# A change to a kernel

A Trainium2 kernel in raw Bass. Each change is traced through the code before it is run; then its result is given, and at the end why.

## The inputs

From the reference program:

~~~python
kernel_name = 'mk_recurrent_d1_jaxref_r4_cfdb0b'
_drawn_inputs = setup_inputs
def setup_inputs(seed: int=0):
    np.random.seed(seed)
    _w = jnp.asarray
    def _L0_attn_setup():
        import jax, jax.numpy as jnp
        import numpy as np
        B, T, D, H = (4, 512, 256, 16)
        HD = D // H
        def l2_norm(x, eps=1e-12):
            return x / jnp.maximum(jnp.linalg.norm(x, axis=-1, keepdims=True), eps)
        key = jax.random.key(seed)
        ks = jax.random.split(key, 11)
        std = 0.02
        w = lambda k, shape: jax.random.normal(k, shape, jnp.float32) * std
        return dict(x=jax.random.normal(ks[0], (B, T, D), jnp.float32), Wq=w(ks[1], (D, D)), Wk=w(ks[2], (D, D)), Wv=w(ks[3], (D, D)), Wgamma=w(ks[4], (D, H)), Wf1=w(ks[5], (D, HD)), Wf2=w(ks[6], (HD, D)), Wog1=w(ks[7], (D, HD)), Wog2=w(ks[8], (HD, D)), norm_w=jnp.ones((D,), jnp.float32), Wo=w(ks[9], (D, D)))
    _L0_attn_in = _L0_attn_setup()
    def _L0_ffn_setup():
        import jax, jax.numpy as jnp
        import numpy as np
        B, S, D = (2, 512, 256)
        E, K, DFF = (8, 2, 4 * 256)
        EPS_GATE = 1e-08
        EPS_LN = 1e-05
        key = jax.random.key(seed)
        ks = jax.random.split(key, 4)
        scaled = lambda k, shape, fan: jax.random.normal(k, shape, jnp.float32) / np.sqrt(fan).astype(np.float32)
        return {'x': jax.random.normal(ks[0], (B, S, D), jnp.float32), 'Wg': scaled(ks[1], (D, E), D), 'bg': jnp.zeros((E,), jnp.float32), 'W1': scaled(ks[2], (E, D, DFF), D), 'b1': jnp.zeros((E, DFF), jnp.float32), 'W2': scaled(ks[3], (E, DFF, D), DFF), 'b2': jnp.zeros((E, D), jnp.float32), 'gamma': jnp.ones((D,), jnp.float32), 'beta': jnp.zeros((D,), jnp.float32)}
    _L0_ffn_in = _L0_ffn_setup()
    _d = {'L0_attn_x': _L0_attn_in['x'], 'L0_attn_Wq': _L0_attn_in['Wq'], 'L0_attn_Wk': _L0_attn_in['Wk'], 'L0_attn_Wv': _L0_attn_in['Wv'], 'L0_attn_Wgamma': _L0_attn_in['Wgamma'], 'L0_attn_Wf1': _L0_attn_in['Wf1'], 'L0_attn_Wf2': _L0_attn_in['Wf2'], 'L0_attn_Wog1': _L0_attn_in['Wog1'], 'L0_attn_Wog2': _L0_attn_in['Wog2'], 'L0_attn_norm_w': _L0_attn_in['norm_w'], 'L0_attn_Wo': _L0_attn_in['Wo'], 'L0_ffn_Wg': _L0_ffn_in['Wg'], 'L0_ffn_bg': _L0_ffn_in['bg'], 'L0_ffn_W1': _L0_ffn_in['W1'], 'L0_ffn_b1': _L0_ffn_in['b1'], 'L0_ffn_W2': _L0_ffn_in['W2'], 'L0_ffn_b2': _L0_ffn_in['b2'], 'L0_ffn_gamma': _L0_ffn_in['gamma'], 'L0_ffn_beta': _L0_ffn_in['beta']}
    _x0 = _d['L0_attn_x']
    _d['L0_attn_x'] = jax.random.normal(jax.random.fold_in(jax.random.key(seed), 1), (8, 512, 256), dtype=_x0.dtype)
    del _x0
    return _d
def setup_inputs(seed=0):
    import zlib
    import numpy as np
    out = dict(_drawn_inputs(seed))
    spreads = {'L0_attn_norm_w': (1.0, 0.2),
     'L0_ffn_bg': (0.0, 0.1),
     'L0_ffn_b1': (0.0, 0.365),
     'L0_ffn_b2': (0.0, 0.1),
     'L0_ffn_gamma': (1.0, 0.2),
     'L0_ffn_beta': (0.0, 0.404)}
    factors = {'L0_attn_Wgamma': 8.0,
     'L0_attn_Wf1': 8.0,
     'L0_attn_Wf2': 8.0,
     'L0_attn_Wog1': 8.0,
     'L0_attn_Wog2': 8.0}
    for name, (base, spread) in spreads.items():
        noise = np.random.default_rng([zlib.crc32(name.encode()), seed]).standard_normal(out[name].shape)
        drawn = base * np.exp(spread * noise) if base else spread * noise
        out[name] = jnp.asarray(drawn.astype(out[name].dtype))
    for name, factor in factors.items():
        out[name] = (out[name] * factor).astype(out[name].dtype)
    return out
~~~

## The kernel

This version passes the check below. Parts that the changes do not touch are left out, as marked.

~~~python
from contextlib import ExitStack
import concourse.bass as bass
from concourse import mybir
F32 = mybir.dt.float32
ALU = mybir.AluOpType
ACT = mybir.ActivationFunctionType
AX = mybir.AxisListType
P = 128
B, T, D = 8, 512, 256
H, HD = 16, 16
E, DFF = 8, 1024
KC = D // P
FC = DFF // P
NT = B * T // P
# ... lines 15 to 17 left out
MT = 256
MH = MT // P
NM = (2 * B * T - E) // MT + E
RING = 16
NP = RING // 2
NCH = T // RING
ROW = HD + 1
CHAIN = 9
EPS = 1e-5
ZR = 3
ZP = P
ZN = NM * MT // (ZP * ZR)
RS = 4
OB = 6
SL = 4
FR = 16
# ... lines 34 to 39 stand in the diff
GM = 4
YR = 3
SR = 4
RB = 3
GATED = 3
SHARED = 7
LAND0, LAND_STEP = 390.0, 15.9
PAIR_STEP = 3.83
def build(nc, x, wq, wk, wv, wgamma, wf1, wf2, wog1, wog2, norm_w, wo,
          wg, bg, w1, b1, w2, b2, gamma, beta, out):
    ctx = ExitStack()
    with ctx:
# ... lines 52 to 55 left out
        def sem(name):
            return ctx.enter_context(nc.semaphore(name))
        rec_d = nc.dram_tensor("rec_d", [NCH, RING, B, H, REC], F32, kind="Internal").ap()
# ... lines 59 to 61 left out
        x_acc = sb("x_acc", [P, NT, XW])
        ident = sb("ident", [P, P])
        tri = sb("tri", [P, P])
        ones = sb("ones", [P, P])
# ... lines 66 to 70 left out
        wo_sb = sb("wo_sb", [P, KC, D])
# ... lines 72 to 81 left out
        stats = sb("stats", [P, NT, 6])
        nmean = sb("nmean", [P, NT])
        var = sb("var", [P, NT])
        rstd = sb("rstd", [P, NT])
        shift = sb("shift", [P, NT])
        lt = sb("lt", [P, 3, 8])
        neghalf = sb("neghalf", [P, NT])
# ... lines 89 to 93 left out
        xTs = [xT2[:, n, :, :] for n in range(2)]
        t1 = [sb(f"t1_{n}", [2 * HD, P]) for n in range(2)]
        work = sb("work", [P, 32 * D])
# ... lines 97 to 129 left out
        gT = sb("gT", [P, 2, KC, 2 * P])
        o4 = YR * 2 * GM * D
        yab = wts[:, 0:o4].rearrange("p (r c g d) -> p r c g d", r=YR, c=2, g=GM)
        yn = wts[:, o4:o4 + 2 * GM * D].rearrange("p (u d) -> p u d", u=2 * GM)
        rbh = sb("rbh", [P, RB, RING, REC])
        state = sb("state", [P, SR, HD, HD])
        prod_a = sb("prod_a", [P, NP, 3, HD, ROW])
# ... lines 137 to 139 left out
        cross = sb("cross", [P, 2, NP, HD])
        pair = sb("pair", [P, 2, NP])
        obh = sb("obh", [P, OB, RING, HD])
        psA = [ps(f"psA{n}", [P, 512]) for n in range(2)]
        psB = [ps(f"psB{n}", [P, 512]) for n in range(2)]
# ... lines 145 to 159 stand in the diff
        s_pool0 = sem("s_pool0")
        s_id = sem("s_id")
        s_st = sem("s_st")
# ... lines 163 to 208 left out
        s_hb = sem("s_hb")
        s_y = sem("s_y")
        s_ys = sem("s_ys")
# ... lines 212 to 218 left out
        s_yl = [sem(f"s_yl{n}") for n in range(YR)]
        s_yab = sem("s_yab")
# ... lines 221 to 223 left out
        s_g2 = sem("s_g2")
        s_rb = [sem(f"s_rb{n}") for n in range(RB)]
# ... lines 226 to 232 left out
        s_og = sem("s_og")
        s_od = [sem(f"s_od{n}") for n in range(OB)]
        s_fl = [sem(f"s_fl{n}") for n in range(SL)]
# ... lines 236 to 244 stand in the diff
        s_sgm = sem("s_sgm")
        s_xl = [sem(f"s_xl{n}") for n in range(SL)]
        s_res = sem("s_res")
        s_out = [sem(f"s_out{n}") for n in range(SL)]
# ... lines 249 to 255 left out
        xs_v = xs_d.rearrange("(t s p) d -> t p s d", s=MH, p=P)
        y_v = y_d[0:2 * NT * P, :].rearrange("(c g n p) d -> c g p n d", c=2, n=GM, p=P)
# ... lines 258 to 269 left out
        def prepared(c):
            return 8 * min(c + 1, SHARED + 1) + (c >= SHARED) + 3 * max(0, c - SHARED)
        def shared(g):
            return g // NP >= SHARED
# ... lines 274 to 279 stand in the diff
            n, u = g % NP, g // NP % RB
            wide = [P, 2, HD, HD]
            rows = rbh[:, u, 2 * n:2 * n + 2, :].rearrange("p j c -> p (j c)")[:, F_:2 * REC - F_ + 2 * A_]
# ... lines 283 to 285 left out
        def read_left(eng, g):
            n, u = (g - 1) % NP, (g - 1) // NP % RB
            eng.tensor_tensor(prod_q[:, g % SR, 0, :, 0:HD], state[:, g % SR, :, :],
                              over_v(rbh[:, u, 2 * n + 1, Q_:Q_ + HD]), ALU.mult).then_inc(s_q, 1)
        def read_found(eng, g):
            n, u = g % NP, g // NP % RB
            eng.tensor_tensor(prod_q[:, g % SR, 1, :, 0:HD], state[:, g % SR, :, :],
                              over_v(rbh[:, u, 2 * n, Q_:Q_ + HD]), ALU.mult).then_inc(s_q, 1)
        def read_both(eng, g):
            n, u = g % NP, g // NP % RB
# ... lines 296 to 300 left out
        def _(sp):
            def load_x(g):
                for n in range(*STATS[g]):
                    sp.dma_start(x_acc[:, n, 0:D], x_v[n]).then_inc(s_x[g], 16)
# ... lines 305 to 309 left out
            for w, lo, hi in ((wv, 0, D), (wgamma, D, D + H), (wg, D + H, D + H + E)):
                sp.dma_start(w_vgg[:, :, lo:hi], w.rearrange("(c p) n -> p c n", p=P)).then_inc(s_w, 16)
# ... lines 312 to 317 left out
            sp.dma_start(wo_sb[:, :, :], wo.rearrange("(c p) n -> p c n", p=P)).then_inc(s_c, 16)
# ... lines 319 to 337 left out
            def next_chunk(c):
                sp.wait_ge(s_og, c + 1)
                sp.wait_ge(s_recd[(c + RB) % RS], 16 * ((c + RB) // RS + 1))
# ... lines 341 to 356 left out
            for u in range(2):
                sp.wait_ge(s_yd[u], 16 * MH * ((NM + 1 - u) // 2))
            def fetch(n):
                sp.wait_ge(s_od[n % OB], 16 * (n // OB + 1))
                if n >= FR:
                    sp.wait_ge(s_oT, n - FR + 1)
                if n >= SL:
                    sp.wait_ge(s_fb, n - SL + 1)
                sp.dma_start(f_on[:, n % FR, :], o_r[n]).then_inc(s_fl[n % SL], 16)
            def fetch_x(n):
                if n >= SL:
                    sp.wait_ge(s_out[n % SL], 16 * (n // SL))
                sp.dma_start(fx[:, n % SL, :], x_v[n]).then_inc(s_xl[n % SL], 16)
            def store(n):
                sp.wait_ge(s_res, n + 1)
# ... lines 372 to 395 stand in the diff
        @block.gpsimd
        def _(pool):
            pool.memset(w_up[:, :], 0.0).then_inc(s_pool0, 1)
            pool.memset(zero[:, :], 0.0).then_inc(s_pool0, 1)
            pool.iota(x_acc[:, :, D + 1], [[P, NT]], base=0, channel_multiplier=1,
# ... lines 401 to 404 left out
            pool.memset(ident[:, :], 0.0).then_inc(s_id, 1)
            pool.memset(tri[:, :], 1.0).then_inc(s_id, 1)
            pool.memset(ones[:, :], 1.0).then_inc(s_id, 1)
            pool.memset(neghalf[:, :], -0.5).then_inc(s_id, 1)
# ... lines 409 to 416 left out
            def scales(g):
                lo, hi = STATS[g]
                pool.wait_ge(s_var, g + 1)
                pool.tensor_tensor(rstd[:, lo:hi], var[:, lo:hi], neghalf[:, lo:hi], ALU.pow).then_inc(s_pr, 1)
                pool.wait_ge(s_pr, g + 1)
                pool.tensor_tensor(shift[:, lo:hi], nmean[:, lo:hi], rstd[:, lo:hi], ALU.mult).then_inc(s_rstd, hi - lo)
            def factors(n, u, first, last):
# ... lines 424 to 432 left out
                pool.tensor_tensor(rinv[:, u, :], ssm[:, u, :], neghalf[:, 0:H], ALU.pow).then_inc(s_ng, 1)
# ... lines 434 to 446 left out
            def scatter(n, c):
                pool.indirect_dma_start(xs_d, bass.IndirectOffsetOnAxis(idx[:, 2 * n + c:2 * n + c + 1], 0),
                                        x_acc[:, n, :], None).then_inc(s_sc, 16)
# ... lines 450 to 452 left out
            pool.tensor_copy(x_acc[:, :, D], gs[:, 4, :]).then_inc(s_idx, 1)
            pool.tensor_scalar(x_acc[:, :, D + 1], x_acc[:, :, D + 1], float(NT * P), None, ALU.add).then_inc(s_idx, 1)
# ... lines 455 to 458 left out
            def number(t):
                v = t % 2
                pool.wait_ge(s_xg[v], 16 * (t // 2 + 1))
                if t >= 2:
                    pool.wait_ge(s_yd[v], 16 * MH * (t // 2))
                pool.tensor_copy(ids[:, v, :], xg[v][:, :, D + 1]).then_inc(s_ids, 1)
            def land(t, q):
                v = t % 2
                pool.wait_ge(s_ids, t + 1)
                if t >= 1:
                    pool.wait_ge(s_yd[1 - v], 16 * MH * ((t + 1) // 2))
                if t >= 2:
                    pool.wait_ge(s_yd[v], 16 * MH * (t // 2))
                pool.wait_ge(s_ys, t * MH + (q + 3))
                pool.indirect_dma_start(y_d, bass.IndirectOffsetOnAxis(ids[:, v, q:q + 1], 0),
                                        ysb[v][:, q, :], None).then_inc(s_yd[v], 16)
            def spreads(j):
                lo, hi = 2 * j, 2 * j + 2
                pool.wait_ge(s_sq, hi)
                pool.tensor_scalar(ysq[:, lo:hi], ysq[:, lo:hi], 1.0 / D, EPS, ALU.mult, ALU.add).then_inc(s_yp, 1)
                pool.wait_ge(s_yp, 2 * j + 1)
                pool.tensor_tensor(yrs[:, lo:hi], ysq[:, lo:hi], neghalf[:, lo:hi], ALU.pow).then_inc(s_yp, 1)
                pool.wait_ge(s_yp, 2 * j + 2)
                pool.wait_ge(s_ynm, j + 1)
                pool.tensor_tensor(ysh[:, lo:hi], ynm[:, lo:hi], yrs[:, lo:hi], ALU.mult).then_inc(s_yr, 1)
            def products(g):
                c, n = g // NP, g % NP
                pool.wait_ge(s_chain, g * CHAIN + 1)
                if n == 0 and c == SHARED:
                    pool.wait_ge(s_prep, prepared(c))
                if n == 0 and c > SHARED:
                    pool.wait_ge(s_pp, 3 * (c - SHARED))
# ... lines 491 to 494 left out
                    read_found(pool, g)
                else:
                    read_both(pool, g)
# ... lines 498 to 506 stand in the diff
                pool.tensor_tensor(fx[:, n % SL, :], fx[:, n % SL, :], f_sg[:, n % SL, :], ALU.add).then_inc(s_res, 1)
            def prepare_part(c, part):
                u, done = c % RB, 3 * (c - SHARED - 1)
                rows = rbh[:, u, :, :].rearrange("p (n j) c -> p n (j c)", j=2)
                wide = [P, NP, 2, HD]
# ... lines 512 to 515 left out
                if part == 0:
                    pool.wait_ge(s_rb[u], c // RB * 16 + 16)
# ... lines 518 to 522 left out
                    pool.wait_ge(s_pp, done + 2)
                    pool.tensor_tensor(fk, fk, both(REC + F_), ALU.mult).then_inc(s_pp, 1)
            number(0)
            landed = 0
# ... lines 527 to 556 stand in the diff
        @block.scalar
        def _(act):
            def normal(n):
                act.wait_ge(s_rstd, n + 1)
                act.activation(x_acc[:, n, 0:D], x_acc[:, n, 0:D], ACT.Identity, bias=shift[:, bass.ds(n, 1)],
                               scale=rstd[:, bass.ds(n, 1)]).then_inc(s_xn, 1)
            def turned(n, u, first):
# ... lines 564 to 567 left out
                act.activation(xTs[u][:, :, :], psT[u][:, 0:D].rearrange("p (c t) -> p c t", c=KC), ACT.Copy)\
# ... lines 569 to 571 left out
            def silus(n, u4, first, last):
# ... lines 573 to 579 left out
                act.activation(t1[u][:, :], psT[u][0:2 * HD, D:D + P], ACT.Copy).then_inc(s_t1, 1)
# ... lines 581 to 585 left out
                act.activation(sg[:, u, :], psA[u][:, :], ACT.Sigmoid).then_inc(s_sg, 1)
# ... lines 587 to 591 left out
                act.activation(gam[:, u, :], psB[u][:, D:D + H], ACT.Sigmoid).then_inc(s_gam, 1)
                act.activation(rec[:, u4, :, V_:V_ + HD], heads(psB[u][:, 0:D]), ACT.Copy).then_inc(s_v, 1)
# ... lines 594 to 609 left out
            act.activation(b1_sb[:, :], psT[0][:, 0:E * FC], ACT.Copy).then_inc(s_b1, 1)
            act.wait_ge(s_c, 16 * N_C)
            act.activation(wo_sb[:, 0, :], wo_sb[:, 0, :], ACT.Copy, scale=nw[:, 0:1]).then_inc(s_hb, 4)
            act.activation(wo_sb[:, 1, :], wo_sb[:, 1, :], ACT.Copy, scale=nw[:, 1:2]).then_inc(s_ys, 2)
# ... lines 614 to 626 left out
            def turn_rows(t, v):
                act.wait_ge(s_xgT, t + 1)
                act.activation(xgT[:, :, :], psT[0][:, :].rearrange("p (c t) -> p c t", c=KC), ACT.Copy).then_inc(s_xgs, 1)
            def expert_tile(t, v, first, last):
                e = act.value_load(etab[0:1, bass.ds(t, 1)], min_val=0, max_val=E - 1)
                for m in range(FC):
                    act.wait_ge(s_h, t * (FC // 2) + (m // 2 + 1))
                    act.activation(hT[:, m, :], psA[m // 2 % 2][:, m % 2 * MT:(m % 2 + 1) * MT], ACT.Gelu,
                                   bias=b1_sb[:, bass.ds(e * FC + m, 1)]).then_inc(s_hb, 1)
# ... lines 636 to 640 left out
                for q in range(MH):
                    act.wait_ge(s_y, t * MH + (q + 1))
                    if not first:
                        act.wait_ge(s_yd[v], (t // 2) * (16 * MH))
                    act.activation(ysb[v][:, q, :], psF[q][:, 0:D], ACT.Copy, scale=xg[v][:, q, D:D + 1]).then_inc(s_ys, 1)
                if last == 0:
                    load_w2(later, v)
                if last == 0:
                    act.wait_ge(s_ys, t * MH + (MH + 2))
# ... lines 650 to 666 left out
            for u in range(2):
                act.wait_ge(s_yd[u], 16 * MH * ((NM + 1 - u) // 2))
            def load_y(g):
                for c in range(2):
                    act.dma_start(yab[:, g % YR, c, :, :], y_v[c, g]).then_inc(s_yl[g % YR], 16)
            def summed(n):
                return sums[n // 2 % 2][:, n % 2 * D:(n % 2 + 1) * D]
            def moments(j):
                lo, hi = 2 * j, 2 * j + 2
                act.wait_ge(s_yab, j + 1)
                for n in range(lo, hi):
                    if j > 0:
                        act.wait_ge(s_sq, n - 1)
                    act.activation(junk[:, n % 2, :], summed(n), ACT.Copy, accum_out=ysum[:, n:n + 1]).then_inc(s_sum, 1)
                act.wait_ge(s_sum, hi)
                act.activation(ynm[:, lo:hi], ysum[:, lo:hi], ACT.Copy, scale=-1.0 / D).then_inc(s_ynm, 1)
                act.wait_ge(s_ynm, j + 1)
                for n in range(lo, hi):
                    act.activation(junk[:, n % 2, :], summed(n), ACT.Square, bias=ynm[:, n:n + 1],
                                   accum_out=ysq[:, n:n + 1]).then_inc(s_sq, 1)
            def normed(j):
                act.wait_ge(s_yr, j + 1)
                for n in range(2 * j, 2 * j + 2):
                    if j >= GM:
                        act.wait_ge(s_yT, j - GM + 1)
                    act.activation(yn[:, n % (2 * GM), :], summed(n), ACT.Identity, bias=ysh[:, n:n + 1],
                                   scale=yrs[:, n:n + 1]).then_inc(s_yn, 1)
            def silu_g(j):
                act.wait_ge(s_yT, j + 1)
                if j >= 2:
                    act.wait_ge(s_gB, j - 1)
                for c in range(KC):
                    act.activation(gT[:, j % 2, c, :], psT[0][:, c * 2 * P:(c + 1) * 2 * P], ACT.Silu,
# ... lines 700 to 736 stand in the diff
                pe.wait_ge(s_xn, n + 1)
                if not first:
                    pe.wait_ge(s_t1, n - 1)
                for c in range(KC):
                    mm = pe.transpose(psT[u][:, c * P:(c + 1) * P], x_acc[:, n, c * P:(c + 1) * P], ident[:, :])
                mm.then_inc(s_T, 1)
            def project(n, u, first, last):
# ... lines 744 to 746 left out
                for c in range(KC):
                    mm = pe.matmul(psT[u][0:2 * HD, D:D + P], w_low[:, c, :], xTs[u][:, c, :],
                                   start=(c == 0), stop=(c == KC - 1))
                mm.then_inc(s_L, 1)
                if not first:
                    pe.wait_ge(s_kq, n - 1)
                for c in range(KC):
                    mm = pe.matmul(psA[u][:, :], xTs[u][:, c, :], w_kq[:, c, :], start=(c == 0), stop=(c == KC - 1))
                mm.then_inc(s_A, 1)
# ... lines 756 to 758 left out
                for c in range(KC):
                    mm = pe.matmul(psB[u][:, 0:D + H + E], xTs[u][:, c, :], w_vgg[:, c, :],
                                   start=(c == 0), stop=(c == KC - 1))
                mm.then_inc(s_Bp, 1)
# ... lines 763 to 772 left out
            pe.transpose(psT[0][:, 0:E * FC], b1_rows[:, :], ident[0:E * FC, 0:E * FC]).then_inc(s_b1t, 1)
            pe.wait_ge(s_kq, NT)
            pe.wait_ge(s_lg, NT)
            pe.wait_ge(s_sel, 1)
# ... lines 777 to 782 stand in the diff
                for c in range(KC):
                    for q in range(MH):
                        mm = pe.transpose(psT[0][:, c * MT + q * P:c * MT + (q + 1) * P],
                                          xg[v][:, q, c * P:(c + 1) * P], ident[:, :])
                mm.then_inc(s_xgT, 1)
            def expert_tile(t, v, nth, last):
# ... lines 789 to 791 left out
                for m in range(FC):
                    if m % 2 == 0:
                        pe.wait_ge(s_hb, t * FC + (m + 2))
                    for c in range(KC):
                        mm = pe.matmul(psA[m // 2 % 2][:, m % 2 * MT:(m % 2 + 1) * MT], w1_sb[v][:, c, m * P:(m + 1) * P],
                                       xgT[:, c, :], start=(c == 0), stop=(c == KC - 1))
                    if m % 2 == 1:
                        mm.then_inc(s_h, 1)
# ... lines 800 to 802 left out
                for q in range(MH):
                    pe.wait_ge(s_ys, t * MH + (q + 1))
                    for m in range(FC):
                        if q == 0:
                            pe.wait_ge(s_hb, t * FC + (m + 5))
                        pe.matmul(psF[q][:, 0:D], hT[:, m, q * P:(q + 1) * P], w2_sb[v][:, m, :],
                                  start=(m == 0), stop=False)
                    pe.matmul(psF[q][:, 0:D], ones[0:1, :], b2_flat[:, bass.ds(e * D, D)], start=False, stop=True)\
                        .then_inc(s_y, 1)
            turn_rows(0, 0, 0)
            with pe.Fori(0, (NM - 1) // 2) as tp:
                for v in range(2):
                    expert_tile(tp * 2 + v, v, tp, False)
            expert_tile(NM - 1, 0, (NM - 1) // 2, True)
            def add_experts(j):
                g = j // 2
                pe.wait_ge(s_yl[g % YR], 32 * (g // YR + 1))
                if j >= 2:
                    pe.wait_ge(s_yn, 2 * (j - 1))
                for n in range(2 * j, 2 * j + 2):
                    for c in range(2):
                        mm = pe.matmul(sums[j % 2][:, n % 2 * D:(n % 2 + 1) * D], ident[:, :], yab[:, g % YR, c, n % GM, :],
                                       start=(c == 0), stop=(c == 1))
# ... lines 826 to 833 stand in the diff
                    for n in range(2 * j, 2 * j + 2):
                        mm = pe.transpose(psT[0][:, (2 * c + n % 2) * P:(2 * c + n % 2 + 1) * P],
                                          yn[:, n % (2 * GM), c * P:(c + 1) * P], ident[:, :])
                mm.then_inc(s_yT, 1)
            def turn_back(j):
                pe.wait_ge(s_gT, KC * (j + 1))
                if j > 0:
                    pe.wait_ge(s_g2, 2 * j)
                for n in range(2):
                    for c in range(KC):
# ... lines 844 to 874 stand in the diff
                st = stats[:, lo:hi, :]
                n = hi - lo
                me, mo, ve, vo = st[:, :, 1], st[:, :, 4], st[:, :, 2], st[:, :, 5]
                dve.tensor_tensor(lt[:, 1, 0:n], me, mo, ALU.subtract).then_inc(count, 1)
                dve.tensor_tensor(lt[:, 0, 0:n], me, mo, ALU.add).then_inc(count, 1)
                dve.tensor_tensor(lt[:, 2, 0:n], ve, vo, ALU.add).then_inc(count, 1)
                dve.wait_ge(count, at + 1)
                dve.scalar_tensor_tensor(out=lt[:, 1, 0:n], in0=lt[:, 1, 0:n], scalar=D / 4.0, in1=lt[:, 1, 0:n],
                                         op0=ALU.mult, op1=ALU.mult).then_inc(count, 1)
                dve.wait_ge(count, at + 2)
                dve.tensor_scalar(nmean[:, lo:hi], lt[:, 0, 0:n], -0.5, None, ALU.mult).then_inc(count, 1)
                dve.wait_ge(count, at + 4)
                dve.tensor_tensor(lt[:, 2, 0:n], lt[:, 2, 0:n], lt[:, 1, 0:n], ALU.add).then_inc(count, 1)
                dve.wait_ge(count, at + 6)
            def in_stats(g):
                lo, hi = STATS[g]
                dve.wait_ge(s_x[g], 16 * (hi - lo))
                for n in range(lo, hi):
                    dve.bn_stats(stats[:, n, :], x_acc[:, n, 0:D]).then_inc(s_st, 1)
                dve.wait_ge(s_st, hi)
                spread(lo, hi, s_stc, 6 * g)
                dve.tensor_scalar(var[:, lo:hi], lt[:, 2, 0:hi - lo], 1.0 / D, EPS, ALU.mult, ALU.add).then_inc(s_var, 1)
# ... lines 897 to 907 left out
            def square_sums(n):
                u = n % 2
                dve.wait_ge(s_v, n + 1)
                dve.tensor_tensor(logits[:, n, :], psB[u][:, D + H:D + H + E], bg_bc[:, :], ALU.add).then_inc(s_lg, 1)
# ... lines 912 to 914 left out
                dve.tensor_reduce(ss[:, u, :], heads(ksq), AX.X, ALU.add).then_inc(s_ss, 1)
# ... lines 916 to 926 left out
            def route():
# ... lines 928 to 940 left out
                dve.tensor_tensor(ex, logits[:, :, :], over_e(0), ALU.subtract).then_inc(s_gt, 1)
# ... lines 942 to 955 left out
                dve.tensor_tensor(sel.rearrange("p (t e) -> p t e", e=E), m1, m2, ALU.add).then_inc(s_sel, 1)
# ... lines 957 to 961 left out
                dve.tensor_tensor(x_acc[:, :, D], gs[:, 2, :], gs[:, 0, :], ALU.mult).then_inc(s_gate1, 1)
# ... lines 963 to 970 left out
                link(dve.tensor_tensor(nte[:, 2, :], nte[:, 1, :], nte[:, 0, :], ALU.subtract))
                link(dve.tensor_scalar(nte[:, 2, :], nte[:, 2, :], float(MT), None, ALU.mult))
                link(dve.tensor_tensor(cum[:, :, :], cum[:, :, :], tot[:, :, :], ALU.subtract))
                link(dve.tensor_tensor(cum[:, :, :], cum[:, :, :], psT[0][:, 0:NT * E].rearrange("p (t e) -> p t e", e=E), ALU.add))
                link(dve.tensor_tensor(cum[:, :, :], cum[:, :, :], nte[:, 2, :].unsqueeze(1).broadcast_to(wide), ALU.add))
                for c, mask in enumerate((m1, m2)):
                    link(dve.tensor_tensor(mask, mask, cum[:, :, :], ALU.mult))
                    link(dve.tensor_reduce(slot[:, :, c], mask, AX.X, ALU.add))
                across = [P, NM, E - 1]
                link(dve.tensor_tensor(cmpt[:, :, :], tidx[:, :].unsqueeze(2).broadcast_to(across),
                                       nte[:, 1, 0:E - 1].unsqueeze(1).broadcast_to(across), ALU.is_ge))
                link(dve.tensor_reduce(etab_f[:, :], cmpt[:, :, :], AX.X, ALU.add))
                dve.tensor_copy(etab[:, :], etab_f[:, :]).then_inc(s_slot, 2)
            def out_stats(n):
                dve.wait_ge(s_fl[n % SL], 16 * (n // SL + 1))
# ... lines 986 to 1000 stand in the diff
                k1, q1 = tok[:, :, 0, K_:K_ + HD], tok[:, :, 0, Q_:Q_ + HD]
                first = prepared(c - 1)
                dve.tensor_tensor(cross[:, 1, :, :], a2, k1, ALU.mult).then_inc(s_prep, 1)
# ... lines 1004 to 1009 left out
                dve.tensor_reduce(pair[:, :, :], cross[:, :, :, :], AX.X, ALU.add).then_inc(s_prep, 1)
                dve.wait_ge(s_prep, first + 6)
                dve.tensor_tensor(f1, f1, f2_, ALU.mult).then_inc(s_prep, 1)
                if c >= SHARED:
                    dve.tensor_copy(home_a, a1).then_inc(s_prep, 1)
                dve.wait_ge(s_prep, prepared(c))
            def prepared_rows(c, u):
                dve.wait_ge(s_pp, 3 * (c - SHARED))
                dve.wait_ge(s_chain, c * NP * CHAIN)
                tok = rbh[:, u, :, :].rearrange("p (n j) c -> p n j c", j=2)
                dve.tensor_copy(prod_a[:, :, 0:3:2, :, HD], tok[:, :, :, V_:V_ + HD]).then_inc(s_prep, 1)
                dve.tensor_copy(home_a, tok[:, :, 0, A_:A_ + HD]).then_inc(s_prep, 1)
                dve.tensor_reduce(pair[:, :, :], cross[:, :, :, :], AX.X, ALU.add).then_inc(s_prep, 1)
# ... lines 1023 to 1025 left out
            def sum_row(g, side):
                row = 2 * g - 1 + side
                c = row // RING
                dve.wait_ge(s_q, min(2 * g + 1, T))
                dve.wait_ge(s_chain, min(g + 1, T // 2) * CHAIN)
                if row % RING == 0 and c >= OB:
                    dve.wait_ge(s_od[c % OB], c // OB * 16)
                dve.tensor_reduce(obh[:, c % OB, row % RING, :], prod_q[:, g % SR, side, :, :], AX.X, ALU.add).then_inc(s_o, 1)
            def two_steps(g, tile=None):
# ... lines 1035 to 1047 left out
                dve.tensor_reduce(ubuf[:, par, :, :], prod_a[:, n, 0:3:2, :, :], AX.X, ALU.add).then_inc(s_chain, 1)
# ... lines 1049 to 1065 left out
                dve.tensor_tensor(decayed, decayed, outer[:, 0, :, :], ALU.add).then_inc(s_chain, 1)
# ... lines 1067 to 1071 left out
                dve.tensor_tensor(new, decayed, outer[:, 1, :, :], ALU.add).then_inc(s_chain, 2)
                if g > 1:
                    sum_row(g - 2, 1)
            def two_shared_steps(g, out_tile=None):
                n, u, par = g % NP, g // NP % RB, g % 2
                old, new = state[:, g % SR, :, :], state[:, (g + 1) % SR, :, :]
                u1, u2, raw = home_u[:, par, 0, :], home_u[:, par, 1, :], ubuf[:, par, 1, :]
                done = g * CHAIN + 1
                dve.wait_ge(s_chain, done)
                dve.tensor_tensor(prod_a[:, n, 0, :, 0:HD], old, over_v(home_a[:, n, :]), ALU.mult).then_inc(s_chain, 1)
                sum_row(g - 2, 0)
                dve.wait_ge(s_chain, done + 1)
                dve.tensor_reduce(u1, prod_a[:, n, 0, :, :], AX.X, ALU.add).then_inc(s_chain, 1)
                sum_row(g - 2, 1)
                dve.wait_ge(s_chain, done + 2)
                dve.tensor_tensor(home_o, over_v(rbh[:, u, 2 * n, K_:K_ + HD]), over_k(u1), ALU.mult).then_inc(s_chain, 1)
                dve.wait_ge(s_dec, g + 1)
                dve.tensor_reduce(raw, prod_a[:, n, 2, :, :], AX.X, ALU.add).then_inc(s_chain, 1)
                dve.tensor_scalar(prod_q[:, g % SR, 1, :, HD], u1, pair[:, 0, n:n + 1], None, ALU.mult).then_inc(s_chain, 1)
                dve.wait_ge(s_chain, done + 4)
                dve.scalar_tensor_tensor(out=u2, in0=u1, scalar=pair[:, 1, n:n + 1], in1=raw, op0=ALU.mult, op1=ALU.add)\
                    .then_inc(s_chain, 1)
                dve.wait_ge(s_chain, done + 3)
                dve.tensor_tensor(home_o, prod_a[:, n, 1, :, 0:HD], home_o, ALU.add).then_inc(s_chain, 1)
                dve.wait_ge(s_chain, done + 6)
                dve.tensor_tensor(outer[:, 1, :, :], over_v(rbh[:, u, 2 * n + 1, K_:K_ + HD]), over_k(u2), ALU.mult)\
                    .then_inc(s_chain, 1)
                if out_tile is not None and out_tile < NT - 1:
# ... lines 1100 to 1112 stand in the diff
                if c <= SHARED:
                    prepare(c, u)
                else:
                    prepared_rows(c, u)
                for n in range(NP):
                    if slots is not None and slots + n == NT + 1:
                        route()
                    if n == GATED and 0 < c <= SHARED:
# ... lines 1121 to 1127 stand in the diff
            in_stats(1)
            dve.wait_ge(s_w, 16 * N_W)
            for n in range(HEAD):
                silu(n)
# ... lines 1132 to 1134 left out
                if n + 1 < HEAD:
                    scale_k(n)
                    scale_a(n)
            for r in range(SR):
                dve.memset(prod_q[:, r, 0, :, HD], 0.0).then_inc(s_pad, 1)
# ... lines 1140 to 1146 stand in the diff
                for side in range(2):
                    sum_row(g, side)
# ... lines 1149 to 1155 stand in the diff
            gated(NT - 1)
_INS = ['L0_attn_x', 'L0_attn_Wq', 'L0_attn_Wk', 'L0_attn_Wv', 'L0_attn_Wgamma', 'L0_attn_Wf1', 'L0_attn_Wf2',
        'L0_attn_Wog1', 'L0_attn_Wog2', 'L0_attn_norm_w', 'L0_attn_Wo', 'L0_ffn_Wg', 'L0_ffn_bg', 'L0_ffn_W1',
        'L0_ffn_b1', 'L0_ffn_W2', 'L0_ffn_b2', 'L0_ffn_gamma', 'L0_ffn_beta']
_OUTS = [((B, T, D), 'float32')]
# ... lines 1161 to 1178 left out
~~~

## The check

Each version is built for the chip and then run in the instruction-level simulator with its race detector on. The run must end, and the outputs must be finite and agree with the reference within bounds. A version can fail by a data race, a semaphore race, a deadlock, NaN or inf, wrong values, a read of memory that it has not written, or a refusal by the build. The simulator fills memory that was never written with NaN and refuses most reads of bytes that still belong to an earlier tile.

## Change 1, to the kernel above

~~~diff
--- before.py
+++ after.py
@@ -34,6 +34,8 @@
 XW = D + 2
 HEAD = 4
 WOVEN = NCH - 4
+FIRST = WOVEN * NP - 3
+OUTS = T // 2 - FIRST
 LAG = 5
 STATS = ((0, 4), (4, 8), (8, 16), (16, 24), (24, 32))
 NORMS = tuple((q, q + 4) for q in range(0, NT - 4, 4)) + ((NT - 4, NT - 1), (NT - 1, NT))
@@ -145,15 +147,16 @@
         psF = [ps(f"psF{n}", [P, 512]) for n in range(2)]
         psT = [ps(f"psT{n}", [P, 512]) for n in range(2)]
         sums = [psF[0], psF[1]]
-        home_a = psT[1][:, 0:NP * HD].rearrange("p (n k) -> p n k", n=NP)
         home_u = psB[1][:, 0:4 * HD].rearrange("p (r j v) -> p r j v", r=2, j=2)
         home_o = psB[1][:, 4 * HD:4 * HD + HD * HD].rearrange("p (v k) -> p v k", v=HD)
-        oTs = xTs
+        home_a = psB[1][:, 4 * HD + HD * HD:4 * HD + HD * HD + NP * HD].rearrange("p (n k) -> p n k", n=NP)
         sel = gw[:, 0, :, :].rearrange("p t e -> p (t e)")
         b2_flat = b2_sb[:, :, :].rearrange("a e n -> a (e n)")
         f_on = work[:, 0:FR * D].rearrange("p (u d) -> p u d", u=FR)
         fx, f_sg = (work[:, (FR + n * SL) * D:(FR + (n + 1) * SL) * D].rearrange("p (u d) -> p u d", u=SL)
                     for n in range(2))
+        o5 = (FR + 2 * SL) * D
+        oTs = work[:, o5:o5 + 4 * D].rearrange("p (u h c t) -> p u h c t", u=2, h=2, c=KC)
         s_x = [sem(f"s_x{n}") for n in range(len(STATS))]
         s_w = sem("s_w")
         s_c = sem("s_c")
@@ -236,9 +239,9 @@
         s_fb = sem("s_fb")
         s_fs = sem("s_fs")
         s_fv = sem("s_fv")
-        s_fp = sem("s_fp")
         s_fr = sem("s_fr")
-        s_on = sem("s_on")
+        s_ws = sem("s_ws")
+        s_wc = sem("s_wc")
         s_oT = sem("s_oT")
         s_oTs = sem("s_oTs")
         s_s = sem("s_s")
@@ -274,6 +277,8 @@
         def gate_outputs(eng, c):
             eng.tensor_tensor(obh[:, c % OB, :, :], obh[:, c % OB, :, :], rbh[:, c % RB, :, O_:O_ + HD], ALU.mult)\
                 .then_inc(s_og, 1)
+        def projected(n):
+            return psA[(n + 1) // 2 % 2 if n == NT - 1 else n // 2 % 2][:, n % 2 * D:(n % 2 + 1) * D]
         def over_v(row):
             return row.unsqueeze(1).broadcast_to([P, HD, HD])
         def decay_and_read(eng, g):
@@ -372,24 +377,24 @@
                 sp.dma_start(out_v[n], fx[:, n % SL, :]).then_inc(s_out[n % SL], 16)
             for n in range(2):
                 fetch(n)
-            for s in range((NCH - WOVEN) * NP):
+            for s in range(OUTS):
                 if s + 2 < NT - 1:
                     fetch(s + 2)
                 if s >= LAG + 1:
                     store(s - LAG - 1)
-                if s + 2 >= LAG:
+                if LAG <= s + 2 < NT + LAG:
                     fetch_x(s + 2 - LAG)
-                if s % NP == GATED:
-                    c = WOVEN + s // NP - 1
+                if (FIRST + s) % NP == GATED:
+                    c = (FIRST + s) // NP - 1
                     sp.wait_ge(s_og, c + 1)
                     if c + RB < NCH:
                         load_chunk(c + RB, c % RB)
                     store_chunk(c)
             store_chunk(NCH - 1)
             fetch(NT - 1)
-            for n in range((NCH - WOVEN) * NP - LAG - 1, NT):
+            for n in range(OUTS - LAG - 1, NT):
                 store(n)
-                if n + 3 < NT:
+                if OUTS + 2 - LAG <= n + 3 < NT:
                     fetch_x(n + 3)
             for u in range(SL):
                 sp.wait_ge(s_out[u], 16 * (NT // SL))
@@ -498,9 +503,7 @@
             def out_scales(q):
                 lo, hi = NORMS[q]
                 pool.wait_ge(s_fv, q + 1)
-                pool.tensor_tensor(rstd[:, lo:hi], var[:, lo:hi], neghalf[:, lo:hi], ALU.pow).then_inc(s_fp, 1)
-                pool.wait_ge(s_fp, q + 1)
-                pool.tensor_tensor(shift[:, lo:hi], nmean[:, lo:hi], rstd[:, lo:hi], ALU.mult).then_inc(s_fr, hi - lo)
+                pool.tensor_tensor(rstd[:, lo:hi], var[:, lo:hi], neghalf[:, lo:hi], ALU.pow).then_inc(s_fr, hi - lo)
             def sum_up(n):
                 pool.wait_ge(s_xl[n % SL], 16 * (n // SL + 1))
                 pool.wait_ge(s_sgm, n + 1)
@@ -527,30 +530,30 @@
             for g in range(SHARED * NP, T // 2):
                 products(g)
                 ready = LAND0 + landed // MH * LAND_STEP
-                if landed < NM * MH and (g - SHARED * NP) * PAIR_STEP + LAND0 >= ready or g >= WOVEN * NP - 1:
+                if landed < NM * MH and (g - SHARED * NP) * PAIR_STEP + LAND0 >= ready or g >= FIRST - 1:
                     while landed < NM * MH:
                         t, q = divmod(landed, MH)
                         land(t, q)
                         if q == 0 and t + 1 < NM:
                             number(t + 1)
                         landed += 1
-                        if g < WOVEN * NP - 1:
+                        if g < FIRST - 1:
                             break
                 if g % NP == GATED and g // NP > SHARED:
                     pool.wait_ge(s_o, g // NP * RING)
                     gate_outputs(pool, g // NP - 1)
                 if 4 <= g % NP < 7 and g // NP + 1 < NCH:
                     prepare_part(g // NP + 1, g % NP - 4)
-                s = g - WOVEN * NP
+                s = g - FIRST
                 if s >= 0:
                     for q, (lo, hi) in enumerate(NORMS):
                         if s == hi:
                             out_scales(q)
                     if s > LAG:
                         sum_up(s - LAG - 1)
-                    if s % 2 == 0:
+                    if s % 2 == 0 and s < NT:
                         spreads(s // 2)
-            for n in range((NCH - WOVEN) * NP - LAG - 1, NT):
+            for n in range(OUTS - LAG - 1, NT):
                 if n == NT - 1:
                     out_scales(len(NORMS) - 1)
                 sum_up(n)
@@ -700,37 +703,33 @@
                                    bias=gb[:, 1, c:c + 1], scale=gb[:, 0, c:c + 1]).then_inc(s_gT, 1)
             def turned_back(j):
                 act.wait_ge(s_gB, j + 1)
-                act.activation(x_acc[:, 2 * j:2 * j + 2, 0:D], psB[0][:, :].rearrange("p (n d) -> p n d", n=2), ACT.Copy)\
-                    .then_inc(s_g2, 2)
-            def out_normed(n):
-                act.wait_ge(s_fr, n + 1)
-                act.activation(f_on[:, n % FR, :], f_on[:, n % FR, :], ACT.Identity, bias=shift[:, n:n + 1],
-                               scale=rstd[:, n:n + 1]).then_inc(s_on, 1)
-            def out_turned(n):
-                act.wait_ge(s_oT, n + 1)
-                if n >= 2:
-                    act.wait_ge(s_s, n - 1)
-                act.activation(oTs[n % 2][:, :, :], psT[0][:, 0:D].rearrange("p (c t) -> p c t", c=KC), ACT.Copy)\
-                    .then_inc(s_oTs, 1)
+                act.activation(x_acc[:, 2 * j:2 * j + 2, 0:D], psB[0][:, :].rearrange("p (n d) -> p n d", n=2), ACT.Copy,
+                               scale=float(D) ** 0.5).then_inc(s_g2, 2)
+            def out_turned(lo, hi):
+                k = lo // 2
+                act.wait_ge(s_oT, hi)
+                if k >= 2:
+                    act.wait_ge(s_s, 2 * k - 2)
+                act.activation(oTs[:, k % 2, lo % 2:lo % 2 + hi - lo, :, :],
+                               psT[1][:, lo % 2 * D:(lo % 2 + hi - lo) * D].rearrange("p (h c t) -> p h c t", c=KC, t=P),
+                               ACT.Copy).then_inc(s_oTs, hi - lo)
             for g in range(YR):
                 load_y(g)
             moments(0)
             for j in range(NT // 2):
                 normed(j)
-                if j % 2 == 1 and j // 2 + YR < NT // GM:
-                    act.wait_ge(s_yab, j + 1)
-                    load_y(j // 2 + YR)
+                if j > 0:
+                    out_turned(2 * j - 2, 2 * j)
+                    turned_back(j - 1)
                 if j + 1 < NT // 2:
                     moments(j + 1)
+                if j % 2 == 0 and j // 2 + YR < NT // GM:
+                    act.wait_ge(s_yab, j + 2)
+                    load_y(j // 2 + YR)
                 silu_g(j)
-                if j > 0:
-                    for n in (2 * j - 2, 2 * j - 1):
-                        out_normed(n)
-                        out_turned(n)
-                turned_back(j)
+            turned_back(NT // 2 - 1)
             for n in range(NT - 2, NT):
-                out_normed(n)
-                out_turned(n)
+                out_turned(n, n + 1)
         @block.tensor
         def _(pe):
             def turn(n, u, first):
@@ -777,6 +776,11 @@
             pe.wait_ge(s_b1, 1)
             pe.matmul(psT[0][:, 0:NT * E], tri[:, :], sel, start=True, stop=True).then_inc(s_cnt, 1)
             pe.matmul(psT[1][:, 0:NT * E], ones[:, :], sel, start=True, stop=True).then_inc(s_cnt, 1)
+            pe.wait_ge(s_hb, 4)
+            pe.wait_ge(s_ys, 2)
+            for c in range(KC):
+                mm = pe.matmul(psB[0][:, 0:D], ones[:, :], wo_sb[:, c, :], start=(c == 0), stop=(c == KC - 1))
+            mm.then_inc(s_ws, 1)
             pe.wait_ge(s_slot, 2)
             def turn_rows(t, v, nth):
                 pe.wait_ge(s_xg[v], nth * 16 + 16)
@@ -826,8 +830,6 @@
                 mm.then_inc(s_yab, 1)
             def turn_y(j):
                 pe.wait_ge(s_yn, 2 * j + 2)
-                if j > 1:
-                    pe.wait_ge(s_oTs, 2 * j - 2)
                 if j > 0:
                     pe.wait_ge(s_gT, KC * j)
                 for c in range(KC):
@@ -844,31 +846,40 @@
                         mm = pe.transpose(psB[0][:, n * D + c * P:n * D + (c + 1) * P], gT[:, j % 2, c, n * P:(n + 1) * P],
                                           ident[:, :])
                 mm.then_inc(s_gB, 1)
-            def out_rows(n):
-                v = n % 2
-                pe.wait_ge(s_on, n + 1)
-                if n >= 1:
-                    pe.wait_ge(s_oTs, n)
+            def out_turn(n):
+                pe.wait_ge(s_fl[n % SL], 16 * (n // SL + 1))
+                if n >= 2:
+                    pe.wait_ge(s_oTs, n if n == NT - 1 else n // 2 * 2)
                 for c in range(KC):
-                    mm = pe.transpose(psT[0][:, c * P:(c + 1) * P], f_on[:, n % FR, c * P:(c + 1) * P], ident[:, :])
+                    mm = pe.transpose(psT[1][:, n % 2 * D + c * P:n % 2 * D + (c + 1) * P], f_on[:, n % FR, c * P:(c + 1) * P],
+                                      ident[:, :])
                 mm.then_inc(s_oT, 1)
+            def project_out(n):
                 pe.wait_ge(s_oTs, n + 1)
-                if n >= 2:
-                    pe.wait_ge(s_sgm, n - 1)
+                if n >= 4:
+                    pe.wait_ge(s_sgm, n - 1 if n == NT - 1 else n // 2 * 2 - 2)
                 for c in range(KC):
-                    mm = pe.matmul(psA[v][:, 0:D], oTs[v][:, c, :], wo_sb[:, c, :], start=(c == 0), stop=(c == KC - 1))
+                    mm = pe.matmul(projected(n), oTs[:, n // 2 % 2, n % 2, c, :], wo_sb[:, c, :],
+                                   start=(c == 0), stop=(c == KC - 1))
                 mm.then_inc(s_s, 1)
-            add_experts(0)
+            pe.wait_ge(s_wc, KC)
+            for j in range(2):
+                add_experts(j)
             for j in range(NT // 2):
-                if j + 1 < NT // 2:
-                    add_experts(j + 1)
+                if j > 0:
+                    turn_back(j - 1)
+                    for n in (2 * j - 2, 2 * j - 1):
+                        out_turn(n)
                 turn_y(j)
-                turn_back(j)
+                if j + 2 < NT // 2:
+                    add_experts(j + 2)
                 if j > 0:
                     for n in (2 * j - 2, 2 * j - 1):
-                        out_rows(n)
+                        project_out(n)
+            turn_back(NT // 2 - 1)
             for n in range(NT - 2, NT):
-                out_rows(n)
+                out_turn(n)
+                project_out(n)
         @block.vector
         def _(dve):
             def spread(lo, hi, count, at):
@@ -986,15 +997,31 @@
                 dve.bn_stats(stats[:, n, :], f_on[:, n % FR, :]).then_inc(s_fb, 1)
             def out_spread(q):
                 lo, hi = NORMS[q]
+                st, n = stats[:, lo:hi, :], hi - lo
                 dve.wait_ge(s_fb, hi)
-                spread(lo, hi, s_fs, 6 * q)
-                dve.tensor_scalar(var[:, lo:hi], lt[:, 2, 0:hi - lo], 1.0 / D, EPS, ALU.mult, ALU.add).then_inc(s_fv, 1)
+                if q > 0:
+                    dve.wait_ge(s_fv, q)
+                dve.tensor_tensor(lt[:, 1, 0:n], st[:, :, 1], st[:, :, 4], ALU.subtract).then_inc(s_fs, 1)
+                dve.scalar_tensor_tensor(out=lt[:, 2, 0:n], in0=st[:, :, 2], scalar=D * EPS, in1=st[:, :, 5],
+                                         op0=ALU.add, op1=ALU.add).then_inc(s_fs, 1)
+                dve.wait_ge(s_fs, 3 * q + 1)
+                dve.scalar_tensor_tensor(out=lt[:, 1, 0:n], in0=lt[:, 1, 0:n], scalar=D / 4.0, in1=lt[:, 1, 0:n],
+                                         op0=ALU.mult, op1=ALU.mult).then_inc(s_fs, 1)
+                dve.wait_ge(s_fs, 3 * q + 3)
+                dve.tensor_tensor(var[:, lo:hi], lt[:, 2, 0:n], lt[:, 1, 0:n], ALU.add).then_inc(s_fv, 1)
             def gated(n):
-                dve.wait_ge(s_s, n + 1)
+                dve.wait_ge(s_s, min(n // 2 * 2 + 2, NT - 1) if n < NT - 1 else NT)
                 dve.wait_ge(s_g2, n + 1)
+                dve.wait_ge(s_fr, n + 1)
                 if n >= SL:
                     dve.wait_ge(s_res, n - SL + 1)
-                dve.tensor_tensor(f_sg[:, n % SL, :], psA[n % 2][:, 0:D], x_acc[:, n, 0:D], ALU.mult).then_inc(s_sgm, 1)
+                dve.scalar_tensor_tensor(out=f_sg[:, n % SL, :], in0=projected(n), scalar=rstd[:, n:n + 1],
+                                         in1=x_acc[:, n, 0:D], op0=ALU.mult, op1=ALU.mult).then_inc(s_sgm, 1)
+            def center_weight():
+                dve.wait_ge(s_ws, 1)
+                for c in range(KC):
+                    dve.scalar_tensor_tensor(out=wo_sb[:, c, :], in0=psB[0][:, 0:D], scalar=-1.0 / D, in1=wo_sb[:, c, :],
+                                             op0=ALU.mult, op1=ALU.add).then_inc(s_wc, 1)
             def prepare(c, u):
                 tok = rbh[:, u, :, :].rearrange("p (n j) c -> p n j c", j=2)
                 a1, a2, f1, f2_ = tok[:, :, 0, A_:A_ + HD], tok[:, :, 1, A_:A_ + HD], tok[:, :, 0, F_:F_ + HD], tok[:, :, 1, F_:F_ + HD]
@@ -1100,13 +1127,15 @@
                     out_stats(out_tile)
                 dve.wait_ge(s_chain, done + 8)
                 dve.tensor_tensor(new, home_o, outer[:, 1, :, :], ALU.add).then_inc(s_chain, 1)
-                if out_tile is not None and out_tile >= LAG:
+                if out_tile is not None and LAG <= out_tile < NT + LAG:
                     gated(out_tile - LAG)
                 for q, (lo, hi) in enumerate(NORMS):
                     if out_tile is not None and out_tile == hi - 1 and hi < NT:
                         out_spread(q)
-            def chunk(c, u, slots=None, outs=None):
+            def chunk(c, u, slots=None):
                 dve.wait_ge(s_rb[u], c // RB * 16 + 16)
+                if c == SHARED - 1:
+                    center_weight()
                 if c == SHARED:
                     dve.wait_ge(s_v, NT)
                     dve.wait_ge(s_gam, NT)
@@ -1121,7 +1150,8 @@
                         dve.wait_ge(s_o, c * RING)
                         gate_outputs(dve, c - 1)
                     if shared(c * NP + n):
-                        two_shared_steps(c * NP + n, outs + n if outs is not None else None)
+                        g = c * NP + n
+                        two_shared_steps(g, g - FIRST if g >= FIRST else None)
                     else:
                         two_steps(c * NP + n, slots + n if slots is not None and slots + n <= NT else None)
             in_stats(0)
@@ -1140,7 +1170,7 @@
             dve.memset(state[:, 0, :, :], 0.0).then_inc(s_chain, 1)
             dve.wait_ge(s_pad, SR)
             for c in range(NCH):
-                chunk(c, c % RB, HEAD + c * NP if c < 4 else None, (c - WOVEN) * NP if c >= WOVEN else None)
+                chunk(c, c % RB, HEAD + c * NP if c < 4 else None)
             dve.wait_ge(s_chain, T // 2 * CHAIN + 1)
             read_left(dve, T // 2)
             for g in (T // 2 - 2, T // 2 - 1):
@@ -1149,7 +1179,7 @@
             sum_row(T // 2, 0)
             dve.wait_ge(s_o, NCH * RING)
             gate_outputs(dve, NCH - 1)
-            for n in range((NCH - WOVEN) * NP - LAG, NT - 1):
+            for n in range(OUTS - LAG, NT - 1):
                 gated(n)
             out_stats(NT - 1)
             out_spread(len(NORMS) - 1)
~~~

### Trace

1. Hunks in order.
- Constants: FIRST = 28*8-3 = 221, OUTS = 256-221 = 35 (NT = 32, NP = 8, NCH = 32).
- Buffers: home_a moves from psT[1] to psB[1]; oTs moves into `work`; s_fp and s_on go, s_ws and s_wc come; `projected` maps tiles onto halves of psA.
- SP: the output loop runs OUTS trips, with new fetch_x and store bounds.
- Pool: out_scales drops shift; s = g - FIRST; spreads and tail bounds change.
- ACT: turned_back scales by 16; out_normed goes; out_turned takes pairs from psT[1]; the j loop is reordered.
- PE: column sums of wo_sb into psB[0]; out_rows splits into out_turn and project_out.
- DVE: out_spread is shortened, gated multiplies by rstd, center_weight is new, and tile numbers come from g - FIRST.

2. Space and aliases. home_a covers psB[1] columns 320..447, inside 512. Its printed users are DVE instructions, and the product `old, over_v(home_a...)` has one PSUM input. oTs starts at (16+8)*256 = 6144 and ends at 7168 of 8192, above fx and f_sg. Whether another early alias uses those bytes of `work` is in left-out lines.

3. Algebra. Centring the rows before the product equals subtracting the column mean of the weight: (x - mean)W = x(W - colsum/D). The ones matmul over both c puts the full column sum on every partition, and `scalar=-1.0 / D` subtracts it. The new var is ve + vo + D*EPS + D/4*(me-mo)^2, which is D*(variance+EPS); its -0.5 power is too small by sqrt(D). `scale=float(D) ** 0.5` in turned_back restores it. Values agree.

4. Column sum ordering. PE waits `s_hb, 4` and `s_ys, 2`, posted by the two ACT scalings of wo_sb. These follow ACT's psB reads in a strict FIFO queue, and the DVE logits reads are covered by `s_lg, NT`. DVE reads psB[0] after s_ws. PE waits `s_wc, KC` before any turn_back writes psB[0] or any project_out reads wo_sb. The route at c = 3, n = 5 (4+24+5 = 33) precedes center_weight at c = 6, so s_ws can arrive. Closed.

5. out_spread counts. There are three s_fs increments per q. The wait for 3q+1 covers the subtraction, and 3q+3 covers all three. Reuse of lt waits `s_fv, q`. Closed.

6. psA sharing. Pair (0,1) is in psA[0], (2,3) in psA[1], (28,29) in psA[0]. Tile 30 is in psA[1], and tile 31 in psA[0] columns 256..511. gated(0) waits s_s 2, so PE has finished the bank. project_out(4) waits s_sgm 2; project_out(28) waits 26; project_out(30) waits 28; project_out(31) waits 30. Each bank is drained by DVE before PE returns. Two start=True groups in one bank run one after the other, and the Trainium skill's PSUM page says the flag clears bits, not data, so the first half's finished sum survives.

7. psT[1] and oTs. out_turn(2) waits s_oTs 2; out_turn(31) waits 31. out_turned(30,31) waits s_s 28, so slot 1 was released by projects 26 and 27. Closed.

8. ACT and PE cycle? At j = 1 PE does turn_back(0), out_turn(0), out_turn(1), turn_y(1). ACT does normed(1), out_turned(0,2), turned_back(0), moments(2). moments(2) needs s_yab 3 from add_experts(2), issued at PE j = 0 behind normed(0). load_y(3) waits s_yab 2, which two initial add_experts supply. No cycle here.

9. SP loop: does each fetch follow the store of its chunk? `fetch(n)` waits `s_od[n % OB], 16 * (n // OB + 1)`, which means chunk n of the OB ring has been stored. In the loop the store is under `(FIRST + s) % NP == GATED`. (221+s)%8 = 3 gives s = 6, 14, 22, 30, with c = 27, 28, 29, 30.
- s = 25 fetches 27, stored at s = 6.
- s = 26 fetches 28, stored at s = 14.
- s = 27 fetches 29, stored at s = 22.
- s = 28 has s+2 = 30 < 31, so fetch(30) runs and waits s_od[0] for 96, the sixth store: chunks 0, 6, 12, 18, 24, 30.
`store_chunk(30)` stands at s = 30 on the same SP queue, behind this wait. The old loop started at pair 224, stored chunk 30 at s = 27 and fetched it at s = 28. The body of store_chunk is left out, but the ring count in fetch and in `s_od[c % OB], c // OB * 16` fixes one 16 per chunk. SP blocks on its own later instruction.

10. Consequence. DVE at out_tile 30 (g = 251) calls out_stats(30), which waits s_fl[2] for 128, the eighth load of slot 2 (tiles 2, 6, ..., 30). That load never issues. DVE stops, s_chain stops growing, and Pool stops in products(252) on `s_chain, g * CHAIN + 1`.

11. Pool loop, a separate check. s now reaches 34. NORMS is seven groups up to (24,28), then (28,31) and (31,32). At g = 253, s = 32 equals the last hi, so `if s == hi: out_scales(q)` runs with q = 8 and waits s_fv 9. The ninth s_fv comes from `out_spread(len(NORMS) - 1)`, which DVE issues after all chunks; inside the loop `hi < NT` excludes it. DVE still needs the reads of pair 254, through `s_q, min(2 * g + 1, T)` in sum_row, and products(254) on Pool is behind the wait. This is a second cycle. The old s ended at 31, so the equality never held.

12. Remaining bounds. fetch_x runs to index 31 at s = 34, after store(27) at s = 33, which is what s_out[3] at 112 needs. The tail stores 29..31. gated runs to 29 in the loop, then 30, then 31. These close.

13. Weighing. The SP self-wait at s = 28 is met first and holds on every schedule; the Pool wait at g = 253 would stop the kernel even without it. No race or value fault was found earlier. The forecast is a hang late in the recurrence, at tile 30 of the output part.

Verdict before the run: it deadlocks (chance of passing: 3 in 100).

### Result

The version deadlocked.

~~~text
DeadlockException: Deadlock detected!
simulate(): machine quiescent with 16 timeline(s) still parked — deadlock:
  Core 0: SP waits for an instruction of its own.
  The program has branches, so an instruction said to be still to come may never run.
  Core 0: SP is stuck at I-605 (EventSemaphore, just before kernel.py:370): s_od0 (Sem192) is 80 and must be >= 96. SP I-621 (DMACopy, kernel.py:342) would add 16, but comes 9 instructions after this wait, on the same engine.
  Core 0: PL is stuck at I-3033 (TensorTensor, kernel.py:289): s_chain (Sem186) is 2268 and must be >= 2269. DVE I-12990 (TensorTensor, kernel.py:1129) would add 1, but comes 1 instruction after I-12988, where DVE is stuck; 36 more instructions would add to it.
  Core 0: PE is stuck at I-5970 (Matmult, kernel.py:862): s_sgm (Sem211) is 25 and must be >= 26. DVE I-12995 (TensorScalarPtr, kernel.py:1018) would add 1, but comes 4 instructions after I-12988, where DVE is stuck; 6 more instructions would add to it.
  Core 0: DVE is stuck at I-12988 (BNStats, kernel.py:997): s_fl2 (Sem2
~~~

## Trying a fix

Step 9 found this: I-605 is fetch(30), with s_od0 at 80 of 96, and I-621 is the later store_chunk(30). Step 10 gives the DVE and Pool waits; the DVE line is cut. Fetch 30 must follow its store. Step 11's scale group 8 must stay in the tail.

~~~diff
--- before.py
+++ after.py
@@ -379,5 +379,5 @@
                 fetch(n)
             for s in range(OUTS):
-                if s + 2 < NT - 1:
+                if s + 2 < NT - 2:
                     fetch(s + 2)
                 if s >= LAG + 1:
@@ -391,4 +391,6 @@
                         load_chunk(c + RB, c % RB)
                     store_chunk(c)
+                    if c == NCH - 2:
+                        fetch(NT - 2)
             store_chunk(NCH - 1)
             fetch(NT - 1)
@@ -548,5 +550,5 @@
                 if s >= 0:
                     for q, (lo, hi) in enumerate(NORMS):
-                        if s == hi:
+                        if s == hi and hi < NT:
                             out_scales(q)
                     if s > LAG:
~~~

At s = 30 SP needs only s_og 31 and s_res 25 before the store; Pool gives both at pair 251 while DVE waits in out_stats(30). Group 7 is scaled at s = 31, group 8 only after out_spread(8). The tail counts close at 29 to 31. The remaining risk is a race or stale bytes in the new aliases, behind left-out lines, which the hang may have hidden. Chance of passing: 84 in 100.

The patched version passed the check.

The run confirms that the hang is gone with both mends in the simulator; the patched version was not run on a chip. The Pool hunk was not tested alone. The patch cures the order but gives up tile 30's two-trip lead: `out_stats(30)` now awaits gating, store and reload in one pair. "SP needs only s_og 31 and s_res 25" is false: `fetch_x(27)` also needs s_out[3] at 96.

## Why change 1 failed

A sequential queue cannot reach an increment behind its own unmet wait. That rule comes from the code and the message. Before the change the later loop start put the store of chunk 30 one trip ahead of its fetch, and kept the trip number below NT, so no scale group in Pool's loop waited for statistics taken after the loop. A chip would hang too (not run); the Trainium skill's "Debugging Trainium Hangs" lists unsatisfiable semaphore waits as a cause of hangs.

The trace in hindsight. The forecast was right, and steps 9 and 10 decided it. Step 9 took 16 per chunk from the wait formulas because store_chunk's body is left out; the message's "would add 16" settles that. Step 2 left other aliases of `work` open, and the patched version, which keeps oTs there, shows no fault from them in the simulator. Step 11's second cycle was never reached in the failing run. The patched version does not have it: `hi < NT` excludes the last group from Pool's loop.

To carry over. When a change shifts a software-pipelined loop's start, recompute on which trip each wait and the instruction that posts its increment fall, and check that no wait stands ahead of its own producer on one queue. The first and last trips are the likeliest to break. Check also that no equality test on the trip number newly fires because the loop became longer.
